# A change to a kernel

A Trainium2 kernel in raw Bass. Each change is traced through the code before it is run; then its result is given, and at the end why.

## The inputs

From the reference program:

~~~python
kernel_name = 'mk_early_fusion_embed_d2_tok_img1024_r4_03e2ab'
~~~

The reference program's inputs, by name, type and shape:

~~~text
x: float32 [16, 256, 256, 1]
x_txt: int32 [16, 32]
L0_tok_Wa: float32 [1024, 1]
L0_tok_ba: float32 [1]
L0_tok_Wd1: float32 [3072, 3]
L0_tok_bd1: float32 [3]
L0_tok_Wd2: float32 [12288, 3]
L0_tok_bd2: float32 [3]
L0_tok_Wd3: float32 [49152, 3]
L0_tok_bd3: float32 [3]
L0_txt_weight: float32 [50257, 256]
L0_txt_lora_A: float32 [50257, 8]
L0_txt_lora_B: float32 [8, 256]
L0_attn_Wq: float32 [256, 1024]
L0_attn_bq: float32 [1024]
L0_attn_Wk: float32 [256, 1024]
L0_attn_bk: float32 [1024]
L0_attn_Wv: float32 [256, 1024]
L0_attn_bv: float32 [1024]
L0_attn_Wo: float32 [1024, 256]
L0_attn_bo: float32 [256]
L0_ffn_g1: float32 [256]
L0_ffn_Wq: float32 [256, 256]
L0_ffn_Wdkv: float32 [256, 128]
L0_ffn_Wuk: float32 [128, 256]
L0_ffn_Wuv: float32 [128, 256]
L0_ffn_Wo: float32 [256, 256]
L0_ffn_g2: float32 [256]
L0_ffn_gate_w: float32 [256, 8]
L0_ffn_w1: float32 [8, 256, 512]
L0_ffn_w2: float32 [8, 512, 256]
L1_attn_U: float32 [256, 32]
L1_ffn_gate_w: float32 [256, 16]
L1_ffn_gate_b: float32 [16]
L1_ffn_ew1: float32 [16, 256, 512]
L1_ffn_ew3: float32 [16, 256, 512]
L1_ffn_ew2: float32 [16, 512, 256]
L1_ffn_sw1: float32 [2, 256, 512]
L1_ffn_sw3: float32 [2, 256, 512]
L1_ffn_sw2: float32 [2, 512, 256]
~~~

## The kernel

This version passes the check below. Parts that the changes do not touch are left out, as marked.

~~~python
from contextlib import ExitStack
import concourse.bass as bass
import numpy as np
from concourse import mybir
ALU = mybir.AluOpType
ACT = mybir.ActivationFunctionType
AX = mybir.AxisListType
F32 = mybir.dt.float32
F32R = mybir.dt.float32r
BF16 = mybir.dt.bfloat16
I32 = mybir.dt.int32
B, IMG, TXT, D = 16, 256, 32, 256
S = IMG + TXT
TR = 96
NJ = S // TR
NT = B * NJ
NTOK = B * S
KD = D // 128
LN_EPS, RMS_EPS = 1e-5, 1e-6
BANK = 512
NEG = -1e30
class Tally:
    def __init__(self, sem, per, ahead=0):
        self.sem, self.per, self.ahead = sem, per, ahead
    def now(self, b, n):
        assert isinstance(b, int) or self.ahead + n > 0
        return b * self.per + (self.ahead + n)
    def before(self, b, n):
        assert self.ahead + n > self.per
        return b * self.per + (self.ahead + n - self.per)
# ... lines 31 to 36 left out
        self.eng, self.sem, self.n = eng, sem, 0
# ... lines 38 to 42 left out
    def __init__(self, eng, sem, per, ahead=0):
# ... lines 44 to 53 left out
def slot(b, j=None):
    return bass.ds(b * NJ, NJ) if j is None else bass.ds(b * NJ + j, 1)
# ... lines 56 to 59 left out
def split_high(act, to, src):
    return act.activation(to, src, ACT.Copy)
# ... lines 62 to 69 left out
def stage_front(nc, A, keep, sem, sb, pb):
    ident = keep["ident"]
    h0 = keep["h0"]
    NI = B // 4
# ... lines 74 to 112 left out
    h0_img = h0.rearrange("(b s) d -> b s d", b=B)
    with nc.Block() as block:
# ... lines 115 to 146 left out
        def _(pool):
# ... lines 148 to 159 left out
            for q in range(4):
                rows = bass.IndirectOffsetOnAxis(ap=tok_id[:, q:q + 1], axis=0)
                pool.indirect_dma_start(lora[:, q], None, A["L0_txt_lora_A"], rows).then_inc(lora_in, 16)
                pool.indirect_dma_start(text[:, q], None, A["L0_txt_weight"], rows).then_inc(text_in, 16)
# ... lines 164 to 181 left out
        def _(dve):
            ch = Chain(dve, fdve)
            def analyse(src, rows, cols, lv, t):
                n = rows * cols // 2
                lo = low[:, 0:n].rearrange("p (r c) -> p r c", r=rows)
                hi = high[:, 0:n].rearrange("p (r c) -> p r c", r=rows)
                dve.tensor_tensor(lo, src[:, :, 0::2], src[:, :, 1::2], ALU.add)
                ch.link(dve.tensor_tensor(hi, src[:, :, 0::2], src[:, :, 1::2], ALU.subtract))
                to = [a.rearrange("p (r c) -> p r c", r=rows // 2)
# ... lines 191 to 218 left out
            ch.link(dve.tensor_tensor(z[:, :, :], p_sum[:, 0:NI * 10].rearrange("p (t n) -> p t n", n=10),
                                      bias[:, :].unsqueeze(1).to_broadcast([128, NI, 10]), ALU.add))
            bands = z[:, :, 0:9].rearrange("p t (l k) -> p t l k", k=3)
            ch.link(dve.tensor_reduce(zm[:, :, :], bands, AX.X, ALU.max))
            for t in range(NI):
                last = dve.tensor_tensor(z[:, t, 0:9].rearrange("p (l k) -> p l k", k=3),
                                         z[:, t, 0:9].rearrange("p (l k) -> p l k", k=3),
                                         zm[:, t].unsqueeze(2).to_broadcast([128, 3, 3]), ALU.subtract)
# ... lines 227 to 240 left out
            def synthesise(src, lv, t, dst, cols):
                n = 512 >> 2 * lv
                rows = n // cols
                v3 = lambda a: a.rearrange("p (r c) -> p r c", r=rows)
# ... lines 245 to 271 left out
class Heads:
    def __init__(self, nc, sem, sb, pb, name, n_heads, lead, pack, causal, split, use, ring):
        self.nh, self.lead, self.pack, self.causal, self.split, self.use, self.ring = n_heads, lead, pack, causal, split, use, ring
        self.gw = 128 // pack
        self.prob = sb(name + "_prob", [TR, 2, NJ, S], F32)
        self.prob_t = sb(name + "_prob_t", [TR, 2, 2 if split else 1, NJ, S], F32R if split else F32)
# ... lines 278 to 281 left out
        self.p_t = [self.p_t_all[:, kt] for kt in range(NJ)]
# ... lines 283 to 286 left out
        self.exp_done = Tally(sem(name + "_exp_done"), NJ * n)
# ... lines 288 to 293 left out
        self.weighted = Tally(sem(name + "_weighted"), n)
# ... lines 295 to 310 left out
    def pe_turn(self, pe, b, hd, ident):
        wait(pe, self.copied, b, self.na * hd)
        wait(pe, self.copied2, b, hd)
        for j in range(NJ):
            wait(pe, self.scaled, b, NJ * hd + j + 1)
            for kt in range(j + 1 if self.causal else NJ):
                mm = pe.transpose(self.p_t[kt][:, TR * j:TR * j + TR],
                                  self.prob[:, hd % 2, j, TR * kt:TR * kt + TR], ident[0:TR, 0:TR])
        mm.then_inc(self.turned.sem, 1)
    def pe_values(self, pe, b, hd, v):
        if hd % self.pack == 0:
            wait(pe, self.heads_out, b, hd // self.pack)
        at = self.gw * (hd % self.pack)
        for kt in range(NJ):
            n0 = TR * kt if self.causal else 0
            p = tuple(self.prob_t[:, hd % 2, part, kt, n0:S] for part in range(2 if self.split else 1))
            if kt == 0 and not self.split:
                wait(pe, self.copied, b, 2 * hd + 2)
            if kt == (0 if self.split else 2):
                wait(pe, self.copied2, b, hd + 1)
            if self.split:
                mm = matmul3(pe, self.p_o[:, n0:S], v(hd, kt), p, kt == 0 and hd % self.pack == 0,
                             kt == NJ - 1 and hd % self.pack == self.pack - 1)
            else:
                mm = pe.matmul(self.p_o[at:at + self.gw, n0:S], v(hd, kt), p[0], start=kt == 0, stop=kt == NJ - 1)
        mm.then_inc(self.weighted.sem, 1)
# ... lines 337 to 347 left out
    def act_exps(self, act, b, hd):
        wait(act, self.turned, b, hd - 1)
        for j in range(NJ):
# ... lines 351 to 353 left out
            act.activation(self.prob[:, hd % 2, j, 0:n], self.ring[u % len(self.ring)][0:TR, 0:n], ACT.Exp,
                           bias=self.neg_max[:, hd % 2, j:j + 1], accum_out=self.row_sum[:, hd % 2, j:j + 1])\
               .then_inc(self.exp_done.sem, 1)
    def act_scale(self, act, b, hd):
        wait(act, self.inv_done, b, hd + 1)
        for j in range(NJ):
            wait(act, self.exp_done, b, NJ * hd + j + 1)
            p = self.prob[:, hd % 2, j, 0:self.keys(j)]
            act.activation(p, p, ACT.Copy, scale=self.inv_sum[:, hd % 2, j:j + 1]).then_inc(self.scaled.sem, 1)
    def copies(self, eng, b, hd):
        wait(eng, self.turned, b, hd + 1)
        wait(eng, self.weighted, b, hd - 1)
    def act_copies(self, act, b, hd):
        self.copies(act, b, hd)
        if self.split:
            split_high(act, self.prob_t[:, hd % 2, 0], self.p_t_all[:, :, 0:S]).then_inc(self.copied.sem, 1)
            return
        for kt in range(self.na):
            n0 = TR * kt if self.causal else 0
            act.activation(self.prob_t[:, hd % 2, 0, kt, n0:S], self.p_t[kt][:, n0:S], ACT.Copy).then_inc(self.copied.sem, 1)
# ... lines 374 to 390 left out
    def dve_inverse(self, dve, b, hd):
        wait(dve, self.exp_done, b, NJ * hd + NJ)
# ... lines 393 to 400 left out
    def dve_copy(self, dve, b, hd):
        self.copies(dve, b, hd)
        if self.split:
            wait(dve, self.copied, b, hd + 1)
            split_low(dve, self.prob_t[:, hd % 2, 1], self.p_t_all[:, :, 0:S], self.prob_t[:, hd % 2, 0]).then_inc(self.copied2.sem, 1)
            return
        n0 = 2 * TR if self.causal else 0
        dve.tensor_copy(self.prob_t[:, hd % 2, 0, 2, n0:S], self.p_t[2][:, n0:S]).then_inc(self.copied2.sem, 1)
    def dve_out(self, dve, b, hd, out):
        if hd % self.pack == self.pack - 1:
            to, bias = out(hd // self.pack)
            wait(dve, self.weighted, b, hd + 1)
# ... lines 413 to 484 left out
def at_first(tally, n):
    return n
def at_turn(b):
    return lambda tally, n: tally.now(b, n)
def stage_attention(nc, A, keep, sem, sb, pb):
# ... lines 490 to 492 left out
    KE = E // 128
# ... lines 494 to 502 left out
    xn = sb("xn", [TR, NJ, D], F32)
# ... lines 504 to 530 left out
    h_done = Tally(sem("h_done"), 2 * KE, 2 * KE)
    empties = {"q": lambda m: (q_low, m + 1), "k": lambda m: (k_low, m + 1), "v": lambda m: (v_low, m + 1),
               "s": lambda hd, j: (heads.exp_done, NJ * hd + j + 1), "o": lambda m, i: (h_done, 2 * m + i + 1),
# ... lines 534 to 541 left out
    turned_x = Tally(sem("turned_x"), KD, KD)
    xn_done = Tally(sem("xn_done"), NJ, NJ)
# ... lines 544 to 553 left out
    with nc.Block() as block:
# ... lines 555 to 577 left out
        def _(pool):
# ... lines 579 to 584 left out
            norm.pool_inverse(pool, eps, minus_half, at_first)
            with pool.Fori(0, B) as b:
                norm.pool_inverse(pool, eps, minus_half, at_turn(b))
        @block.scalar
        def _(act):
            for i, (name, w, k, scale) in enumerate(raws):
                act.wait_ge(raw_in[i % 2], 16 * (i // 2 + 1))
                act.activation(w[:, 0, k], raw[:, i % 2], ACT.Copy, scale=scale).then_inc(raw_high, 1)
            act.wait_ge(w_in, 16 * 5)
            act.activation(bq[:, :], bq[:, :], ACT.Copy, scale=HD ** -0.5).then_inc(bq_done, 1)
            act.wait_ge(bq_done, 1)
            act.wait_ge(q_zeroed, 1)
            def x_parts(at):
                for k in range(KD):
                    act.wait_ge(turned_x.sem, at(turned_x, k + 1))
# ... lines 600 to 611 left out
            def v_parts(m):
                def parts(act, b):
                    wait(act, v_full, b, m + 1)
                    wait(act, heads.weighted, b, 2 * m - 2)
# ... lines 616 to 619 left out
            x_parts(at_first)
# ... lines 621 to 625 left out
            extra[X_AT] = join(extra[X_AT], lambda act, b: x_parts(at_turn(b)))
            with act.Fori(0, B) as b:
                heads.act_steps(act, b, extra)
        @block.tensor
        def _(pe):
            parts = lambda t, *at: tuple(t[(slice(None), p, *at)] for p in range(2))
            def turn_x(at, claim):
                pe.wait_ge(xn_done.sem, at(xn_done, NJ))
                for k in range(KD):
                    if claim:
                        claim(at_use("x", k))
                    for j in range(NJ):
                        mm = pe.transpose(ring.bank(at_use("x", k))[:, TR * j:TR * j + TR], xn[:, j, 128 * k:128 * k + 128],
                                          ident[0:TR, 0:TR])
                    mm.then_inc(turned_x.sem, 1)
# ... lines 641 to 663 left out
            turn_x(at_first, None)
# ... lines 665 to 675 left out
            def values(b):
                def parts(hd, kt):
                    if hd % 2 == 0 and kt == 0:
                        wait(pe, v_low, b, hd // 2 + 1)
                    return tuple(v[:, hd // 2 % 2, p, kt, hd % 2:hd % 2 + 2] for p in range(2))
# ... lines 681 to 703 left out
            wait(pe, heads.exp_done, -1, NJ * (NH + LEAD + 1))
            for t in (q_low, k_low, v_low):
                wait(pe, t, -1, KE + LEAD // 2 + 1)
            extra[X_AT] = join(extra[X_AT], lambda pe, b: turn_x(at_turn(b), lambda u: ring.claim(pe, b, u)))
            with pe.Fori(0, B) as b:
# ... lines 709 to 712 left out
        def _(dve):
            dve.wait_ge(h_in[0], 16)
            dve.sem_inc(h_done.sem, h_done.ahead)
            def prepare(tile, at):
                norm.dve_stats(dve, tile, at)
                norm.dve_apply(dve, tile, lambda j: xn[:, j:j + 1], at, xn_done)
# ... lines 719 to 735 left out
            prepare(lambda j: h[:, j:j + 1], at_first)
# ... lines 737 to 747 left out
            x_parts(at_first)
# ... lines 749 to 759 left out
            def add(m):
                def parts(dve, b):
                    wait(dve, h_done, b, 2 * m)
                    for i, tiles in enumerate(halves):
# ... lines 764 to 767 left out
                        dve.tensor_tensor(to, part, to, ALU.add).then_inc(h_done.sem, 1)
                return parts
            next_tile = lambda b: lambda j: h[:, slot(b + 1, j)]
# ... lines 771 to 776 left out
            extra[X_AT] = join(extra[X_AT], lambda dve, b: x_parts(at_turn(b)))
            late = {hd: add(m) for hd, m in out_at.items()}
            late[6] = lambda dve, b: norm.dve_stats(dve, next_tile(b), at_turn(b))
            late[8] = lambda dve, b: norm.dve_apply(dve, next_tile(b), lambda j: xn[:, j:j + 1], at_turn(b), xn_done)
            with dve.Fori(0, B) as b:
                heads.dve_steps(dve, b, out, extra, late)
def stage_latent(nc, A, keep, sem, sb, pb):
    h, rows, ident, logits = keep["h"], keep["rows"], keep["ident"], keep["logits0"]
    NH, HD, HP = 16, 16, 32
    KE = NH * HP // 128
    NE = 8
# ... lines 788 to 795 left out
    gate = sb("gate0", [128, KD, NE], F32)
# ... lines 797 to 811 left out
    c_t = sb("c_t", [128, S], F32)
# ... lines 813 to 826 left out
        for n, at in (("q", q_at), ("k", k_at), ("v", v_at)):
# ... lines 828 to 840 left out
    logits_done = Tally(sem("logits_done"), 1, 1)
    r_t_done = Tally(sem("r_t_done"), KD, KD)
    empties = {"q": lambda m: (q_done, m + 1), "k": lambda m: (k_done, m + 1), "v": lambda m: (v_done, m + 1),
               "s": lambda hd, j: (heads.exp_done, NJ * hd + j + 1), "o": lambda j: (x1_done, j + 1),
               "t": lambda k: (t_t_done, k + 1), "g": lambda _: (logits_done, 1), "c": lambda _: (c_done, 2),
# ... lines 846 to 856 left out
    xn_done = Tally(sem("lxn_done"), NJ, NJ)
# ... lines 858 to 861 left out
    h_done = Tally(sem("lh_done"), 1)
# ... lines 863 to 868 left out
    with nc.Block() as block:
        @block.sync
        def _(sp):
# ... lines 872 to 875 left out
            sp.dma_start(gate[:, :, :], rows_of(A["L0_ffn_gate_w"])).then_inc(w_in, 16)
# ... lines 877 to 883 left out
        def _(pool):
# ... lines 885 to 896 left out
            prepare(at_first)
            with pool.Fori(0, B) as b:
                prepare(at_turn(b))
# ... lines 900 to 902 left out
                pool.tensor_tensor(h[:, slot(b)], h[:, slot(b)], rows[:, slot(b)], ALU.add).then_inc(h_done.sem, 1)
                pool.wait_ge(h_done.sem, h_done.now(b, 1))
                pool.wait_ge(t_done.sem, t_done.now(b, NJ))
                pool.sem_inc(pool_seen, 1)
                pool.tensor_tensor(rows[:, slot(b)], t_rows[:, :, :], zero[:, :, :], ALU.add).then_inc(rows_done.sem, 1)
        @block.scalar
        def _(act):
# ... lines 910 to 915 left out
            def copies(n, dst, full, done, at, scale=None):
                for k in range(KD):
                    act.wait_ge(full.sem, at(full, k + 1))
                    src = ring.bank(at_use(n, k))[:, 0:S]
                    if scale is None:
                        act.activation(dst[:, k], src, ACT.Copy).then_inc(done.sem, 1)
                    else:
                        act.activation(dst[:, k], src, ACT.Identity, scale=scale[:, k:k + 1]).then_inc(done.sem, 1)
            def q_copies(m):
                def copy(act, b):
                    wait(act, q_full, b, m + 1)
                    for i in range(4):
                        r = slice(HP * i, HP * i + HP)
                        ins = act.activation(q_t[r, 4 * (m % KE) + i], ring.bank(at_use("q", m))[r, 0:S], ACT.Copy, scale=HD ** -0.5)
                    ins.then_inc(q_done.sem, 1)
                return copy
            mean_squares(lambda j: rows[:, j:j + 1], mean_sq, at_first, xn_done, sq_done)
            act.wait_ge(w_in, 16 * 11)
            copies("r", r_t, turned_r, r_t_done, at_first, g1)
# ... lines 935 to 940 left out
            late = {9: lambda act, b: mean_squares(lambda j: rows[:, slot(b + 1, j)], mean_sq, at_turn(b), xn_done, sq_done),
                    R_AT: lambda act, b: copies("r", r_t, turned_r, r_t_done, at_turn(b), g1),
                    O_AT + 1: lambda act, b: mean_squares(lambda j: rows[:, slot(b, j)], mean_sq2, at_turn(b), x1_done, sq2_done),
                    T_AT: lambda act, b: copies("t", t_t, turned_t, t_t_done, at_now(b))}
            with act.Fori(0, B) as b:
                heads.act_steps(act, b, extra, late)
        @block.tensor
        def _(pe):
            def turn(src, src_done, full, n, at, b=-1):
                pe.wait_ge(src_done.sem, at(src_done, NJ))
                for k in range(KD):
                    u = at_use(n, k)
                    if not isinstance(b, int):
                        ring.claim(pe, b, u)
                    for j in range(NJ):
                        mm = pe.transpose(ring.bank(u)[:, TR * j:TR * j + TR], src[:, j, 128 * k:128 * k + 128],
                                          ident[0:TR, 0:TR])
                    mm.then_inc(full.sem, 1)
            def claim(pe, b, u):
                if not isinstance(b, int):
                    ring.claim(pe, b, u)
                elif order[u][0] == "s":
                    wait(pe, heads.exp_done, b, NJ * order[u][1])
# ... lines 964 to 970 left out
            def project_q(m):
                def project(pe, b):
                    u = at_use("q", m)
                    claim(pe, b, u)
                    m4 = 4 * (m % KE)
                    for k in range(KD):
                        mm = pe.matmul(ring.bank(u)[:, 0:S], wq[:, k, m4:m4 + 4], r_t[:, k], start=k == 0, stop=k == KD - 1)
                    mm.then_inc(q_full.sem, 1)
                return project
            def project_k(m):
                def project(pe, b):
                    wait(pe, c_done, b, 2)
                    u = at_use("k", m)
                    claim(pe, b, u)
                    m4 = 4 * (m % KE)
                    pe.matmul(ring.bank(u)[:, 0:S], wuk[:, m4:m4 + 4], c_t[:, :], start=True, stop=True).then_inc(k_full.sem, 1)
                return project
            def project_v(m):
                def project(pe, b):
                    u = at_use("v", m)
                    claim(pe, b, u)
                    m4 = 4 * (m % KE)
                    for j in range(NJ):
                        mm = pe.matmul(ring.bank(u)[0:TR, 128 * j:128 * j + 128], c_t[:, TR * j:TR * j + TR], wuv[:, m4:m4 + 4],
                                       start=True, stop=True)
                    mm.then_inc(v_full.sem, 1)
                return project
# ... lines 998 to 1005 left out
            def router(pe, b):
# ... lines 1007 to 1009 left out
                for j in range(NJ):
                    for k in range(KD):
                        mm = pe.matmul(ring.bank(u)[0:TR, NE * j:NE * j + NE], t_t[:, k, TR * j:TR * j + TR], gate[:, k],
# ... lines 1013 to 1021 left out
            def values(b):
                def part(hd, kt):
                    if hd % 4 == 0 and kt == 0:
                        wait(pe, v_done, b, hd // 4 + 1)
                    return v[:, kt, HP * (hd % NH):HP * (hd % NH) + HP]
# ... lines 1027 to 1029 left out
            turn(xr, xr_done, turned_r, "r", at_first)
# ... lines 1031 to 1035 left out
            for m in range(KE, 2 * KE):
                for project, done in ((project_q, q_done), (project_k, k_done), (project_v, v_done)):
                    project(m)(pe, -1)
# ... lines 1039 to 1041 left out
            wait(pe, heads.exp_done, -1, NJ * (NH + LEAD + 1))
            extra = {}
            for hd in range(LEAD, NH + LEAD):
                extra[hd] = join(*[project(at[hd]) for project, at in ((project_q, q_at), (project_k, k_at), (project_v, v_at)) if hd in at])
            late = {R_AT: lambda pe, b: turn(xr, xr_done, turned_r, "r", at_turn(b), b), C_AT: project_c, O_AT: result,
                    T_AT: lambda pe, b: turn(t_rows, t_done, turned_t, "t", at_now(b), b), G_AT: router}
            with pe.Fori(0, B) as b:
                heads.pe_steps(pe, b, ring.claim, q(b), keys, values(b), ident, masks, extra, late)
        @block.vector
        def _(dve):
            dve.sem_inc(x1_done.sem, x1_done.ahead)
            dve.sem_inc(logits_done.sem, logits_done.ahead)
            def prepare(tile, row, at):
                norm.dve_stats(dve, tile, at)
                norm.dve_apply(dve, tile, row, at, xn_done)
# ... lines 1057 to 1064 left out
            prepare(lambda j: h[:, j:j + 1], lambda j: rows[:, j:j + 1], at_first)
            prepare2(lambda j: rows[:, j:j + 1], at_first)
# ... lines 1067 to 1071 left out
            def c_copy(dve, b):
                wait(dve, c_full, b, 2)
                dve.tensor_copy(c_t[:, :], ring.bank(at_use("c", 0))[:, 0:S]).then_inc(c_done.sem, 1)
# ... lines 1075 to 1086 left out
            def add(dve, b):
                for j in range(NJ):
                    dve.wait_ge(out_full.sem, out_full.now(b, j + 1))
                    to = rows[:, slot(b, j)]
                    dve.tensor_tensor(to, ring.bank(at_use("o", j))[0:TR, 0:D].unsqueeze(1), to, ALU.add).then_inc(x1_done.sem, 1)
            def routed_rows(dve, b):
                dve.wait_ge(rms2.done.sem, rms2.done.now(b, 1))
                for j in range(NJ):
                    dve.scalar_tensor_tensor(out=t_rows[:, j:j + 1], in0=rows[:, slot(b, j)], scalar=rms2.inv[:, j:j + 1],
                                             in1=g2[:, :].unsqueeze(1), op0=ALU.mult, op1=ALU.mult).then_inc(t_done.sem, 1)
            def logits_copy(dve, b):
                dve.wait_ge(gated.sem, gated.now(b, 1))
                dve.tensor_copy(logits[:, slot(b)], ring.bank(at_use("g", 0))[0:TR, 0:NJ * NE].rearrange("p (j e) -> p j e", e=NE))\
                   .then_inc(logits_done.sem, 1)
            next_tile = lambda b: lambda j: h[:, slot(b + 1, j)]
            next_row = lambda b: lambda j: rows[:, slot(b + 1, j)]
# ... lines 1103 to 1113 left out
            late = {7: lambda dve, b: norm.dve_stats(dve, next_tile(b), at_turn(b)),
                    8: lambda dve, b: norm.dve_apply(dve, next_tile(b), next_row(b), at_turn(b), xn_done),
                    10: lambda dve, b: prepare2(next_row(b), at_turn(b)),
                    O_AT: add, T_AT: routed_rows, G_AT: logits_copy}
            with dve.Fori(0, B) as b:
                heads.dve_steps(dve, b, out, extra, late)
class Routing:
    def __init__(self, sem, sb, pb, name, n_experts, slots):
# ... lines 1122 to 1137 left out
        self.slot = slots
# ... lines 1139 to 1153 left out
    def dve_top2(self, dve, ch, scores):
        wide = lambda a: a.unsqueeze(2).to_broadcast([TR, NT, self.ne])
        rank = self.rank[:, :].unsqueeze(1).to_broadcast([TR, NT, self.ne])
        for i, (src, to) in enumerate(((scores, self.first), (self.work[:, :, :], self.second))):
            if i:
                ch.link(dve.scalar_tensor_tensor(out=self.work[:, :, :], in0=self.first[:, :, :], scalar=NEG, in1=scores,
# ... lines 1160 to 1193 left out
class Experts:
    def __init__(self, nc, sem, sb, pb, name, tile_rows, turns, per_set, gated, fixed=False):
# ... lines 1196 to 1208 left out
        self.p_x = [pb(f"{name}_p_x{k}", [128, BANK], F32) for k in range(2)]
# ... lines 1210 to 1271 left out
    def pe_turn(self, pe, b, i, ident):
# ... lines 1273 to 1276 left out
        for k in range(KD):
            for j in range(3):
                mm = pe.transpose(self.p_x[k][:, self.r * j:self.r * (j + 1)], self.x[:, u, j, k::2], ident[0:self.r, 0:self.r])
        mm.then_inc(self.turned.sem, 1)
    def act_x(self, act, b, i):
        act.wait_ge(self.turned.sem, 2 if b is None else self.turned.now(b, i))
        for k in range(KD):
            split_high(act, self.x_t[:, 0, k], self.p_x[k][:, 0:self.n]).then_inc(self.x_high.sem, 1)
    def dve_x(self, dve, b, i):
        for k in range(KD):
            dve.wait_ge(self.x_high.sem, k + 1 if b is None else self.x_high.now(b, 2 * (i - 1) + k + 1))
            split_low(dve, self.x_t[:, 1, k], self.p_x[k][:, 0:self.n], self.x_t[:, 0, k]).then_inc(self.x_low.sem, 1)
# ... lines 1289 to 1312 left out
    def dve_up(self, dve, b, i, c):
        if self.gated:
            dve.wait_ge(self.act_done.sem, self.act_done.now(b, 4 * i + c + 1))
            dve.wait_ge(self.y_full.sem, self.y_full.now(b, 3 * i))
            up, gate = self.p_u[c % 2][:, 0:self.n], self.act[:, c % 2]
            dve.tensor_tensor(self.hid[:, 0, c], up, gate, ALU.mult).then_inc(self.hid_high.sem, 1)
            dve.tensor_tensor(self.prod[:, c % 2], up, gate, ALU.mult).then_inc(self.prod_done.sem, 1)
# ... lines 1320 to 1326 left out
        now = not self.fixed and i % self.per_set == 0
# ... lines 1328 to 1334 left out
        now = not self.fixed and i % self.per_set == 0
# ... lines 1336 to 1361 left out
    def dve_add(self, dve, b, i, h, factor):
        for j in range(3):
# ... lines 1364 to 1366 left out
            dve.scalar_tensor_tensor(out=to, in0=self.p_y[n % 2][0:self.r, 0:D].unsqueeze(1), scalar=factor, in1=to,
# ... lines 1368 to 1375 left out
def pool_scatter(pool, slots, rows, dram, limit, done, done_slots):
    if done_slots:
        pool.wait_ge(done_slots[0], done_slots[1])
    for t in range(NT):
        for i in range(2):
            pool.indirect_dma_start(dram, bass.IndirectOffsetOnAxis(ap=slots[:, i, t:t + 1], axis=0), rows[:, t], None,
# ... lines 1382 to 1406 left out
def stage_experts0(nc, A, keep, sem, sb, pb):
    rows, ident, logits = keep["rows"], keep["ident"], keep["logits0"]
    NE, R = 8, 128
# ... lines 1410 to 1430 left out
    with nc.Block() as block:
        @block.gpsimd
        def _(pool):
# ... lines 1434 to 1440 left out
            pool_scatter(pool, rt.slot, rows, xs, SLOTS0 - 1, scattered, (slots_done, 1))
# ... lines 1442 to 1449 left out
        def _(dve):
# ... lines 1451 to 1454 left out
            rt.dve_top2(dve, ch, logits[:, 0:NT])
# ... lines 1456 to 1459 left out
            ch.link(dve.tensor_tensor(filled[:, :, :], rt.until[:, NT - 1].unsqueeze(2).to_broadcast([128, NE, MOST]),
                                      bound[:, :].unsqueeze(1).to_broadcast([128, NE, MOST]), ALU.is_gt))
# ... lines 1462 to 1465 left out
            ch.link(dve.tensor_tensor(rt.place[:, :, :], rt.place[:, :, :],
                                      start[0:TR].unsqueeze(1).to_broadcast([TR, NT, NE]), ALU.add))
            for i, chosen in enumerate((rt.first, rt.second)):
                rt.dve_take(dve, ch, rt.place[:, :, :], chosen, rt.slot_f[:, i])
            dve.tensor_copy(rt.slot[:, :, :], rt.slot_f[:, :, :]).then_inc(slots_done, 1)
            ch.link(dve.tensor_tensor(passed[:, :, :], chunk_id[:, :].unsqueeze(2).to_broadcast([128, NC + 2, NE]),
                                      chunks_until[:, :].unsqueeze(1).to_broadcast([128, NC + 2, NE]), ALU.is_ge))
# ... lines 1473 to 1479 left out
    with ExitStack() as inner:
# ... lines 1481 to 1486 left out
        with nc.Block() as block:
            @block.sync
            def _(sp):
                ex.sp_ahead(sp)
                ex.x_load(sp, None, 0, xs[0:N].rearrange("(j p) d -> p j d", p=R))
                with sp.Fori(0, ex.turns) as b:
# ... lines 1493 to 1498 left out
            @block.gpsimd
            def _(pool):
                def load(b, s):
                    u = s % 2
                    if b is None:
                        pool.tensor_copy(w_row_now[:, 0:1], w_row[:, 0:1]).then_inc(row_copied.sem, 1)
                        pool.wait_ge(row_copied.sem, 1)
                    else:
                        pool.tensor_copy(w_row_now[:, u:u + 1], w_row[:, bass.ds(b * 2 + s, 1)]).then_inc(row_copied.sem, 1)
                        pool.wait_ge(row_copied.sem, row_copied.now(b, s))
                    for p in ex.pieces:
                        ex.raw_free(pool, b, s, p)
                        if b is not None:
                            pool.sem_inc(rseen, 1)
                        pool.indirect_dma_start(ex.raw[p][:, :], None, weights[p],
                                                bass.IndirectOffsetOnAxis(ap=w_row_now[:, u:u + 1], axis=0))\
                            .then_inc(ex.raw_in[p].sem, 16)
                load(None, 0)
                with pool.Fori(0, ex.turns) as b:
                    for s in range(1, 3):
                        load(b, s)
                for p in ex.pieces:
                    pool.wait_ge(ex.raw_in[p].sem, ex.raw_in[p].now(ex.turns, 0))
            @block.scalar
            def _(act):
                ex.act_ahead(act)
                for p in ex.pieces:
                    ex.w_high_part(act, None, 0, p)
                ex.act_x(act, None, 0)
                with act.Fori(0, ex.turns) as b:
                    for i in range(2):
                        ex.act_chunk(act, b, i)
            @block.tensor
            def _(pe):
                ex.pe_ahead(pe)
                ex.pe_turn(pe, None, 0, ident)
                with pe.Fori(0, ex.turns) as b:
                    for i in range(2):
                        ex.pe_up(pe, b, i)
                        ex.pe_turn(pe, b, i + 1, ident)
                        ex.pe_down(pe, b, i)
            @block.vector
            def _(dve):
                ex.dve_ahead(dve)
                for p in ex.pieces:
                    ex.w_low_part(dve, None, 0, p)
                ex.dve_x(dve, None, 0)
                with dve.Fori(0, ex.turns) as b:
                    for i in range(2):
                        ex.dve_chunk(dve, b, i)
                        ex.dve_out(dve, b, i)
def stage_distance(nc, A, keep, sem, sb, pb):
    h, rows, ident, logits = keep["h"], keep["rows"], keep["ident"], keep["logits1"]
    R, NE = 32, 16
    u3 = sb("u3", [128, KD, 3, R], F32)
    gate = sb("gate1", [128, KD, NE], F32)
    minus_half = sb("minus_half5", [TR, NJ], F32)
    eps = sb("ln_eps5", [TR, NJ], F32)
    zero = sb("zero5", [TR, NJ, D], F32)
    xn = sb("dxn", [TR, NJ, D], F32)
    xc = sb("dxc", [TR, NJ, D], F32)
    x_t = sb("dx_t", [128, KD, S], F32)
    c_t = sb("dc_t", [128, KD, S], F32)
    q_t = sb("dq_t", [3 * R, S], F32)
    k_t = sb("dk_t", [3 * R, S], F32)
    prob = sb("dprob", [TR, NJ, S], F32)
    prob_t = sb("dprob_t", [TR, NJ, S], F32)
    neg_max = sb("dneg_max", [TR, NJ], F32)
    row_sum = sb("drow_sum", [TR, NJ], F32)
    inv_sum = sb("dinv_sum", [TR, NJ], F32)
    p_s = [pb(f"dp_s{j}", [TR, BANK], F32) for j in range(NJ)]
    p_t = [pb(f"dp_t{j}", [TR, BANK], F32) for j in range(NJ)]
    p_x = [pb(f"dp_x{k}", [128, BANK], F32) for k in range(KD)]
    cb = Combine(sem, sb, "cb0", keep["slots0"], keep["weight0"], ahead=1)
    norm = Norm(sem, sb, "ln5", ahead=1)
    norm_c = Norm(sem, sb, "ln6", ahead=0)
    xn_done, xc_done = Tally(sem("dxn_done"), NJ, NJ), Tally(sem("dxc_done"), NJ)
    turned_x, turned_c = Tally(sem("dturned_x"), 1, 1), Tally(sem("dturned_c"), 1, 1)
    kept_x, kept_c = Tally(sem("dkept_x"), 1, 1), Tally(sem("dkept_c"), 1, 1)
    x_t_done, c_t_done = Tally(sem("dx_t_done"), KD, KD), Tally(sem("dc_t_done"), KD, KD)
# ... lines 1579 to 1585 stand in the diff
    with nc.Block() as block:
        @block.sync
        def _(sp):
            for i in range(3):
                sp.dma_start(u3[:, :, i], rows_of(A["L1_attn_U"])).then_inc(w_in, 16)
            sp.dma_start(gate[:, :, :], rows_of(A["L1_ffn_gate_w"])).then_inc(w_in, 16)
        @block.gpsimd
        def _(pool):
            pool.memset(minus_half[:, :], -0.5).then_inc(consts, 1)
            pool.memset(eps[:, :], LN_EPS).then_inc(consts, 1)
            pool.memset(zero[:, :, :], 0.0).then_inc(consts, 1)
            pool.wait_ge(consts, 5)
            pool.sem_inc(kept_c.sem, kept_c.ahead)
            def keep_rows(src, src_done, to, done, at):
                pool.wait_ge(src_done.sem, at(src_done, NJ))
                pool.sem_inc(pool_seen, 1)
                pool.tensor_tensor(to, src[:, :, :], zero[:, :, :], ALU.add).then_inc(done.sem, 1)
            cb.pool_gather(pool, 0, keep["ys"], 0)
            cb.pool_gather(pool, 1, keep["ys"], 1)
            norm.pool_inverse(pool, eps, minus_half, at_first)
            keep_rows(xn, xn_done, rows[:, 0:NJ], kept_x, at_first)
            for b in range(B):
                norm.pool_inverse(pool, eps, minus_half, at_turn(b))
                if b + 1 < B:
                    cb.pool_gather(pool, min(b + 2, B - 1), keep["ys"], b + 2)
                keep_rows(xn, xn_done, rows[:, slot(b + 1)], kept_x, at_turn(b))
                norm_c.pool_inverse(pool, eps, minus_half, at_now(b))
                keep_rows(xc, xc_done, rows[:, slot(b)], kept_c, at_now(b))
        @block.scalar
        def _(act):
            act.sem_inc(c_t_done.sem, c_t_done.ahead)
            act.sem_inc(logits_done.sem, logits_done.ahead)
            def project(at):
                act.wait_ge(turned_x.sem, at(turned_x, 1))
                for k in range(KD):
                    act.activation(x_t[:, k], p_x[k][:, 0:S], ACT.Copy).then_inc(x_t_done.sem, 1)
                act.wait_ge(y_full.sem, at(y_full, 1))
                act.activation(q_t[0:R, :], p_x[0][0:R, 0:S], ACT.Copy, scale=2.0).then_inc(y_done.sem, 1)
                act.activation(k_t[0:R, :], p_x[0][0:R, 0:S], ACT.Copy).then_inc(y_done.sem, 1)
                act.activation(q_t[R:2 * R, :], p_x[0][R:2 * R, 0:S], ACT.Square).then_inc(y_done.sem, 1)
                act.activation(k_t[2 * R:3 * R, :], p_x[0][2 * R:3 * R, 0:S], ACT.Square).then_inc(y_done.sem, 1)
            def exps(at):
                for j in range(NJ):
# ... lines 1629 to 1648 stand in the diff
            pe.sem_inc(turned_c.sem, turned_c.ahead)
            pe.sem_inc(weighted.sem, weighted.ahead)
            def turn(src, src_done, done, at):
                pe.wait_ge(src_done.sem, at(src_done, NJ))
                for k in range(KD):
                    for j in range(NJ):
                        mm = pe.transpose(p_x[k][:, TR * j:TR * j + TR], src[:, j, 128 * k:128 * k + 128], ident[0:TR, 0:TR])
                mm.then_inc(done.sem, 1)
            def project(at):
                pe.wait_ge(x_t_done.sem, at(x_t_done, KD))
                for k in range(KD):
                    mm = pe.matmul(p_x[0][0:3 * R, 0:S], u3[:, k], x_t[:, k], start=k == 0, stop=k == KD - 1)
                mm.then_inc(y_full.sem, 1)
            def scores(at):
                pe.wait_ge(y_done.sem, at(y_done, 4))
                for j in range(NJ):
                    pe.matmul(p_s[j][:, 0:S], q_t[:, TR * j:TR * j + TR], k_t[:, :], start=True, stop=True)\
# ... lines 1666 to 1697 stand in the diff
        def _(dve):
            def maxima(at):
                for j in range(NJ):
                    dve.wait_ge(scored.sem, at(scored, j + 1))
                    dve.tensor_reduce(neg_max[:, j:j + 1], p_s[j][:, 0:S], AX.X, ALU.max, negate=True)\
                       .then_inc(max_done.sem, 1)
            dve.memset(q_t[2 * R:3 * R, :], -1.0).then_inc(consts, 1)
            dve.memset(k_t[R:2 * R, :], -1.0).then_inc(consts, 1)
            cb.dve_add(dve, at_first, lambda j: h[:, j:j + 1], lambda i, j: cb.weight[:, i, j:j + 1])
            norm.dve_stats(dve, lambda j: h[:, j:j + 1], at_first)
            norm.dve_apply(dve, lambda j: h[:, j:j + 1], lambda j: xn[:, j:j + 1], at_first, xn_done)
            maxima(at_first)
            with dve.Fori(0, B) as b:
                cb.dve_add(dve, at_turn(b), lambda j: h[:, slot(b + 1, j)], lambda i, j: cb.weight[:, i, slot(b + 1, j)])
                dve.sem_inc(norm.stats_seen, 1)
                norm.dve_stats(dve, lambda j: h[:, slot(b + 1, j)], at_turn(b))
                dve.wait_ge(turned_x.sem, turned_x.before(b, 1))
                dve.wait_ge(kept_x.sem, kept_x.before(b, 1))
                norm.dve_apply(dve, lambda j: h[:, slot(b + 1, j)], lambda j: xn[:, j:j + 1], at_turn(b), xn_done)
                dve.wait_ge(exp_done.sem, exp_done.before(b, NJ))
                dve.reciprocal(inv_sum[:, :], row_sum[:, :]).then_inc(inv_done.sem, 1)
                dve.wait_ge(inv_done.sem, inv_done.now(b, 1))
                for j in range(NJ):
                    dve.wait_ge(weighted.sem, weighted.now(b, j + 1))
                    to = h[:, slot(b, j)]
                    dve.scalar_tensor_tensor(out=to, in0=p_t[j][:, 0:D].unsqueeze(1), scalar=inv_sum[:, j:j + 1], in1=to,
                                             op0=ALU.mult, op1=ALU.add).then_inc(h_done.sem, 1)
                maxima(at_turn(b))
                dve.wait_ge(h_done.sem, h_done.now(b, NJ))
                dve.sem_inc(norm_c.stats_seen, 1)
                norm_c.dve_stats(dve, lambda j: h[:, slot(b, j)], at_now(b))
                dve.wait_ge(turned_c.sem, turned_c.before(b, 1))
                dve.wait_ge(kept_c.sem, kept_c.before(b, 1))
                norm_c.dve_apply(dve, lambda j: h[:, slot(b, j)], lambda j: xc[:, j:j + 1], at_now(b), xc_done)
CAP = 720
LOWEST = -3.4028234663852886e38
def shared_expert(nc, A, keep, sem, e, pool_work, slots=None, weight=None):
    h, rows, ident = keep["h"], keep["rows"], keep["ident"]
    with ExitStack() as inner:
        sb = lambda name, shape, dt: inner.enter_context(nc.sbuf_tensor(name, shape, dt))
        pb = lambda name, shape, dt: inner.enter_context(nc.psum_tensor(name, shape, dt))
        ex = Experts(nc, sem, sb, pb, f"sh{e}", TR, B // 2, 1, True, fixed=True)
        cb = Combine(sem, sb, "cb1", slots, weight, 0) if slots is not None else None
        out_stored = sem(f"out_stored{e}")
        out = keep["out"].rearrange("b (j p) d -> p (b j) d", p=TR)
        with nc.Block() as block:
            @block.sync
            def _(sp):
                ex.x_load(sp, None, 0, rows[:, 0:NJ])
                for p, (name, k) in enumerate((("sw1", KD), ("sw3", KD), ("sw2", 4))):
                    sp.dma_start(ex.raw[p][:, :], A["L1_ffn_" + name][e].rearrange("(p k) n -> p (k n)", k=k)).then_inc(ex.raw_in[p].sem, 16)
                with sp.Fori(0, ex.turns) as b:
                    for i in range(2):
                        ex.x_load(sp, b, i + 1, rows[:, slot(b * 2 + i + 1)])
                    if cb:
                        for i in range(2):
                            sp.wait_ge(cb.added.sem, b * (4 * NJ) + 2 * NJ * (i + 1))
                            sp.dma_start(out[:, slot(b * 2 + i)], h[:, slot(b * 2 + i)]).then_inc(out_stored, 16)
                if cb:
                    sp.wait_ge(out_stored, 16 * B)
            @block.gpsimd
            def _(pool):
                if cb:
                    for b in range(B):
                        cb.pool_gather(pool, b, keep["ys"][0:SLOTS1], b)
                else:
                    pool_work(pool)
            @block.scalar
            def _(act):
                ex.act_ahead(act)
                for p in ex.pieces:
                    ex.w_high_part(act, None, 0, p)
                ex.act_x(act, None, 0)
                with act.Fori(0, ex.turns) as b:
                    for i in range(2):
                        ex.act_chunk(act, b, i)
            @block.tensor
            def _(pe):
                ex.pe_ahead(pe)
                ex.pe_turn(pe, None, 0, ident)
                with pe.Fori(0, ex.turns) as b:
# ... lines 1779 to 1783 left out
            def _(dve):
# ... lines 1785 to 1788 left out
                with dve.Fori(0, ex.turns) as b:
                    for i in range(2):
                        ex.dve_chunk(dve, b, i)
                        ex.dve_add(dve, b, i, lambda j: h[:, slot(b * 2 + i, j)], 0.5)
                        if cb:
                            dve.wait_ge(ex.y_done.sem, ex.y_done.now(b, 3 * i + 3))
                            at = lambda tally, n: b * (2 * tally.per) + (tally.per * i + n)
                            cb.dve_add(dve, at, lambda j: h[:, slot(b * 2 + i, j)], lambda c, j: weight[:, c, slot(b * 2 + i, j)])
def stage_experts1(nc, A, keep, sem, sb, pb):
    rows, ident, logits = keep["rows"], keep["ident"], keep["logits1"]
    xs, ys = keep["xs"], keep["ys"]
    NE, R = 16, 120
# ... lines 1801 to 1807 left out
    rdve, rseen, b_in, shifted, exp_done, slots_done, scattered = route_sem
    steps = 31
    with ExitStack() as inner:
# ... lines 1811 to 1831 left out
        with nc.Block() as block:
# ... lines 1833 to 1841 left out
            def _(act):
                act.wait_ge(shifted, 1)
                act.activation(score[:, :, :], score[:, :, :], ACT.Exp).then_inc(exp_done, 1)
            @block.tensor
            def _(pe):
# ... lines 1847 to 1851 left out
                with pe.Fori(0, steps) as b:
# ... lines 1853 to 1856 left out
            def _(dve):
                ch = Chain(dve, rdve)
                wide = lambda a: a.unsqueeze(2).to_broadcast(shape)
                each = lambda a: a.unsqueeze(1).to_broadcast(shape)
                lg = logits[:, 0:NT]
# ... lines 1862 to 1864 left out
                dve.wait_ge(exp_done, 1)
# ... lines 1866 to 1886 left out
                with dve.Fori(0, steps) as b:
# ... lines 1888 to 1921 left out
                ch.link(dve.tensor_copy(rt.slot[:, :, :], rt.slot_f[:, :, :]))
                ch.link(dve.tensor_scalar(gather_slot[:, :, :], rt.slot_f[:, :, :], float(SLOTS1 - 1), None, ALU.min))
    shared_expert(nc, A, keep, sem, 0, lambda pool: pool_scatter(pool, slots, rows, xs, SLOTS1 - 1, scattered, None))
    with ExitStack() as inner:
# ... lines 1926 to 1928 left out
        with nc.Block() as block:
            @block.sync
            def _(sp):
                ex.sp_ahead(sp)
                ex.x_load(sp, None, 0, xs[0:N].rearrange("(j p) d -> p j d", p=R))
                with sp.Fori(0, ex.turns) as b:
# ... lines 1935 to 1942 left out
            def _(pool):
                def load(b, s, e):
                    for p, (name, k) in enumerate((("ew1", KD), ("ew3", KD), ("ew2", 4))):
                        ex.raw_free(pool, b, s, p)
                        pool.sem_inc(rseen, 1)
                        pool.dma_start(ex.raw[p][:, :].unsqueeze(1),
                                       A["L1_ffn_" + name][e].rearrange("e (p k) n -> p e (k n)", k=k)).then_inc(ex.raw_in[p].sem, 16)
                load(None, 0, slice(0, 1))
                with pool.Fori(0, ex.turns - 1) as b:
# ... lines 1952 to 1958 left out
            def _(act):
# ... lines 1960 to 1963 left out
                with act.Fori(0, ex.turns) as b:
# ... lines 1965 to 1967 left out
            def _(pe):
                ex.pe_ahead(pe)
                ex.pe_turn(pe, None, 0, ident)
                with pe.Fori(0, ex.turns) as b:
# ... lines 1972 to 1976 left out
            def _(dve):
# ... lines 1978 to 1981 left out
                with dve.Fori(0, ex.turns) as b:
# ... lines 1983 to 1987 left out
def build(nc, A, out, debug=None):
    with ExitStack() as whole:
        def sem(name):
            return whole.enter_context(nc.semaphore(name))
        def big(name):
            return whole.enter_context(nc.sbuf_tensor(name, [TR, NT + NJ, D], F32))
        keep = {
            "ident": whole.enter_context(nc.sbuf_tensor("ident", [128, 128], F32)),
            "logits0": whole.enter_context(nc.sbuf_tensor("logits0", [TR, NT + NJ, 8], F32)),
            "logits1": whole.enter_context(nc.sbuf_tensor("logits1", [TR, NT + NJ, 16], F32)),
# ... lines 1998 to 2005 left out
        for n, stage in enumerate(STAGES):
# ... lines 2007 to 2009 left out
            if stage is stage_latent and "rows" not in keep:
                keep["rows"] = big("rows")
            with ExitStack() as here:
# ... lines 2013 to 2017 left out
                pb = lambda name, shape, dt: here.enter_context(nc.psum_tensor(name, shape, dt))
# ... lines 2019 to 2038 left out
def kernel(**inputs):
# ... lines 2040 to 2047 left out
    out = nc.dram_tensor("out_h", (B, S, D), F32, kind="ExternalOutput").ap()
    build(nc, A, out)
    return run_bass_kernel_spmd(nc, [arrays], core_ids=[0]).results[0]["out_h"]
~~~

## The check

Each version is built for the chip and then run in the instruction-level simulator with its race detector on. The run must end, and the outputs must be finite and agree with the reference within bounds. A version can fail by a data race, a semaphore race, a deadlock, NaN or inf, wrong values, a read of memory that it has not written, or a refusal by the build. The simulator fills memory that was never written with NaN and refuses most reads of bytes that still belong to an earlier tile.

## Change 1, to the kernel above

~~~diff
--- before.py
+++ after.py
@@ -1579,7 +1579,7 @@
     y_full, y_done = Tally(sem("dy_full"), 1, 1), Tally(sem("dy_done"), 4, 4)
     scored, max_done, exp_done = (Tally(sem("d" + n), NJ, NJ) for n in ("scored", "max_done", "exp_done"))
     inv_done, h_done = Tally(sem("dinv_done"), 1), Tally(sem("dh_done"), NJ)
-    turned_p, p_t_done = Tally(sem("dturned_p"), 1), Tally(sem("dp_t_done"), NJ)
+    turned_p, p_t_done = Tally(sem("dturned_p"), 1, 1), Tally(sem("dp_t_done"), NJ, NJ)
     weighted = Tally(sem("dweighted"), NJ, NJ)
     gated, logits_done = Tally(sem("dgated"), 1), Tally(sem("dlogits_done"), 1, 1)
     w_in, consts, pool_seen = sem("dist_w_in"), sem("dist_consts"), sem("dpool_seen")
@@ -1629,20 +1629,23 @@
                     act.wait_ge(max_done.sem, at(max_done, j + 1))
                     act.activation(prob[:, j], p_s[j][:, 0:S], ACT.Exp, bias=neg_max[:, j:j + 1],
                                    accum_out=row_sum[:, j:j + 1]).then_inc(exp_done.sem, 1)
+            def keep_turned(at):
+                act.wait_ge(turned_p.sem, at(turned_p, 1))
+                for j in range(NJ):
+                    act.activation(prob_t[:, j], p_t[j][:, 0:S], ACT.Copy).then_inc(p_t_done.sem, 1)
             project(at_first)
             exps(at_first)
+            keep_turned(at_first)
             with act.Fori(0, B) as b:
-                act.wait_ge(turned_p.sem, turned_p.now(b, 1))
-                for j in range(NJ):
-                    act.activation(prob_t[:, j], p_t[j][:, 0:S], ACT.Copy).then_inc(p_t_done.sem, 1)
                 project(at_turn(b))
                 act.wait_ge(inv_done.sem, inv_done.now(b, 1))
                 exps(at_turn(b))
+                keep_turned(at_turn(b))
                 act.wait_ge(turned_c.sem, turned_c.now(b, 1))
                 for k in range(KD):
                     act.activation(c_t[:, k], p_x[k][:, 0:S], ACT.Copy).then_inc(c_t_done.sem, 1)
                 act.wait_ge(gated.sem, gated.now(b, 1))
-                act.activation(logits[:, slot(b)], p_t[0][:, 0:NJ * NE].rearrange("p (j e) -> p j e", e=NE), ACT.Copy)\
+                act.activation(logits[:, slot(b)], p_x[1][0:TR, S:S + NJ * NE].rearrange("p (j e) -> p j e", e=NE), ACT.Copy)\
                    .then_inc(logits_done.sem, 1)
         @block.tensor
         def _(pe):
@@ -1666,32 +1669,39 @@
                       .then_inc(scored.sem, 1)
             pe.wait_ge(consts, 5)
             pe.wait_ge(w_in, 16 * 4)
-            turn(xn, xn_done, turned_x, at_first)
-            project(at_first)
-            scores(at_first)
-            with pe.Fori(0, B) as b:
-                pe.wait_ge(exp_done.sem, exp_done.before(b, NJ))
-                pe.wait_ge(logits_done.sem, logits_done.before(b, 1))
+            def turn_probs(at):
+                pe.wait_ge(exp_done.sem, at(exp_done, NJ))
                 for j in range(NJ):
                     for kt in range(NJ):
                         mm = pe.transpose(p_t[kt][:, TR * j:TR * j + TR], prob[:, j, TR * kt:TR * kt + TR], ident[0:TR, 0:TR])
                 mm.then_inc(turned_p.sem, 1)
+            def weigh(b, j):
+                for kt in range(NJ):
+                    mm = pe.matmul(p_t[j][:, 0:D].unsqueeze(1), prob_t[:, kt, TR * j:TR * j + TR], rows[:, slot(b, kt)],
+                                   start=kt == 0, stop=kt == NJ - 1)
+                mm.then_inc(weighted.sem, 1)
+            turn(xn, xn_done, turned_x, at_first)
+            project(at_first)
+            scores(at_first)
+            turn_probs(at_first)
+            with pe.Fori(0, B) as b:
+                pe.wait_ge(kept_x.sem, kept_x.before(b, 1))
+                pe.wait_ge(p_t_done.sem, p_t_done.before(b, NJ))
+                weigh(b, 0)
                 pe.wait_ge(c_t_done.sem, c_t_done.before(b, KD))
                 turn(xn, xn_done, turned_x, at_turn(b))
-                pe.wait_ge(kept_x.sem, kept_x.before(b, 1))
-                pe.wait_ge(p_t_done.sem, p_t_done.now(b, NJ))
-                for j in range(NJ):
-                    for kt in range(NJ):
-                        mm = pe.matmul(p_t[j][:, 0:D].unsqueeze(1), prob_t[:, kt, TR * j:TR * j + TR], rows[:, slot(b, kt)],
-                                       start=kt == 0, stop=kt == NJ - 1)
-                    mm.then_inc(weighted.sem, 1)
+                weigh(b, 1)
                 project(at_turn(b))
                 scores(at_turn(b))
+                weigh(b, 2)
+                pe.wait_ge(h_done.sem, h_done.now(b, NJ))
+                turn_probs(at_turn(b))
                 turn(xc, xc_done, turned_c, at_now(b))
                 pe.wait_ge(c_t_done.sem, c_t_done.now(b, KD))
+                pe.wait_ge(logits_done.sem, logits_done.before(b, 1))
                 for j in range(NJ):
                     for k in range(KD):
-                        mm = pe.matmul(p_t[0][:, NE * j:NE * j + NE], c_t[:, k, TR * j:TR * j + TR], gate[:, k],
+                        mm = pe.matmul(p_x[1][0:TR, S + NE * j:S + NE * j + NE], c_t[:, k, TR * j:TR * j + TR], gate[:, k],
                                        start=k == 0, stop=k == KD - 1)
                 mm.then_inc(gated.sem, 1)
         @block.vector
~~~

### Trace

1. Hunks in order.
- Tallies: `turned_p` becomes per 1, ahead 1; `p_t_done` becomes per 3, ahead 3.
- ACT: the copies of `p_t[j]` into `prob_t` become `keep_turned(at)`, run once before the loop and then after `exps(at_turn(b))`. The logits copy reads `p_x[1][0:TR, S:S + NJ * NE]` instead of `p_t[0]`.
- PE: `turn_probs` (transposes of `prob` into `p_t`) runs once before the loop and then late in each trip. `weigh(b, j)` is split over three places. The wait on `logits_done.before` moves from the top of the trip to just before the router matmuls, which now write `p_x[1]` columns 288 to 335.

2. Do the new tallies count correctly? Prologue: `exp_done` reaches 3, `turn_probs(at_first)` raises `turned_p` to 1, and `keep_turned(at_first)` raises `p_t_done` to 3.
- Trip 0: PE waits for `p_t_done.before(0, 3)` = 0+3+3-3 = 3. `turn_probs(at_turn(0))` waits for exp_done 6 and makes turned_p 2; ACT waits for `now(0, 1)` = 2 and makes p_t_done 6.
- Trip 7: PE waits for 24, and eight earlier sets of three give 24. Trip 15: PE waits for 48, and ACT ends on turned_p 17.
- No `sem_inc` of the ahead part is needed, because the first run supplies it.

3. Can `weigh(b, 0)` overtake its inputs? It follows `kept_x.before(b, 1)` = b+1, so Pool has finished `rows[:, slot(b)]`. It also follows `p_t_done` = 3b+3, which covers ACT's reads of all three `p_t` banks and its writes of all of `prob_t`. Writing p_t[0], p_t[1] and p_t[2] at different points of the trip is therefore safe against ACT.

4. Can DVE's read of `p_t[j]` meet a PE write? DVE waits for `weighted.now(b, j + 1)` = 3b+3+j+1, and the initial 3 still comes from `pe.sem_inc(weighted.sem, weighted.ahead)`. At trip 0, j=0 it waits for 4, which is `weigh(0, 0)`. Meanwhile PE may be writing p_t[1], another bank. The next writes of the same banks are `turn_probs(at_turn(b))`, after `pe.wait_ge(h_done.sem, h_done.now(b, NJ))` = 3b+3, when all three DVE reads are over.

5. `prob` and `prob_t` reuse. ACT's `exps(at_turn(b))` overwrites `prob`; the preceding `keep_turned` waited for the transposes that read it. `keep_turned(at_turn(b))` overwrites `prob_t` only after turned_p = b+2, which PE posts after `weigh(b, 2)`. The Trainium skill's TensorE page says matmuls start and complete in program order, so that increment covers the earlier reads.

6. Is there a cycle of waits? In trip 0, PE runs weigh 0, turns xn once xn_done is 6 (DVE gets there from turned_x 1 and kept_x 1), then weigh 1, project, scores, weigh 2. DVE takes the reciprocal from exp_done 3, adds the three tiles, then computes `maxima(at_turn(0))`. ACT needs inv_done 1 and max_done 4 to 6 for its exps. PE's h_done 3 comes before those maxima on DVE and its exp_done 6 after them. `turn(xc)` then needs xc_done 3, which DVE reaches from h_done and turned_c.before = 1. Every wait points to work that can proceed, and later trips repeat this.

7. Are the new router operands legal? `p_x[1]` is [128, 512] fp32, one 2 KiB bank. 288+48 = 336 columns fit, and partitions 0:96 match the output rows. Each group over k is closed before the next j. The transposes of xc in columns 0:287 have already been copied by ACT when `pe.wait_ge(c_t_done.sem, c_t_done.now(b, KD))` passes, so clearing written-bits in that bank does no harm.

8. When is ACT's logits read finished with the `p_x[1]` bank? ACT waits for `gated.now(b, 1)` and reads columns 288:336, then raises `logits_done`. PE goes straight from the router of trip b to trip b+1. With b=0:
- `kept_x.before(1, 1)` = 2: Pool's copy of the xn tile, already due.
- `p_t_done.before(1, 3)` = 6: posted by ACT's `keep_turned(at_turn(0))`, ahead of the logits copy in ACT's queue.
- `weigh(1, 0)` writes p_t[0].
- `c_t_done.before(1, 2)` = 4: posted by the c_t copies, also ahead of the logits copy.
- `turn(xn, ...)` waits for xn_done 9, then writes `p_x[0]` and `p_x[1]`.
None of these follows the logits copy on ACT.

9. Could xn_done 9 carry that order indirectly? DVE reaches it in trip 1 through `cb.dve_add`, the norm statistics, `turned_x.before(1, 1)` = 2 and `kept_x.before` = 2, then `norm.dve_apply`. Its printed trip 0 waits name turned_x.before, kept_x.before, exp_done 3, inv_done, weighted, scored, h_done, turned_c.before and kept_c.before. Pool's printed work waits on xn_done and xc_done. The bodies of `Combine` and `Norm` are left out, but their calls are handed neither `logits_done` nor `gated`. The only printed wait on `logits_done` is `pe.wait_ge(logits_done.sem, logits_done.before(b, 1))`, now after both turns of the trip. The first PE wait that follows the logits copy in ACT order is x_t_done in `project(at_turn(1))`, after the transposes of xn.

10. Do the two accesses touch each other? PE's transposes for k=1 write columns 0:287 on all 128 partitions; ACT reads columns 288:335 on partitions 0:95. The bytes are disjoint, so a late read would still see the right bytes. They share one bank and three quadrants, however. The Trainium skill's PSUM page says a TensorE write beside a ScalarE read in one bank and quadrant is a collision even at disjoint columns, with no arbitration, and that guarding must be by bank. Nothing orders the pair in trips 1 to 15. In trip 0, logits_done is only the initial 1, with no earlier read.

11. `turn(xc)` of trip b+1 also precedes the logits wait, but PE has by then seen x_t_done for that trip, which ACT posts after the previous logits copy. That later access closes; the xn transposes do not.

12. Weighing: tallies, score banks and waits hold, and the values would come out right. The fault is the unordered pair in the `p_x[1]` bank: ACT's logits copy of trip b against PE's xn transposes of trip b+1. Forecast: the race detector reports a PSUM bank conflict, first between trips 0 and 1. The doubt is that `weigh(b + 1, 0)` usually lets the short copy finish first, so a check based on overlap in time, or on bytes alone, would let it pass.

Verdict before the run: it fails with a data race (chance of passing: 20 in 100).

### Result

The version failed with a data race.

~~~text
PsumBankConflict: PSUM bank conflict (core 0): PE WRITE(dp_x1) and the earlier Activation READ(dp_x1) both use PSUM bank 7, partitions 0-31, and nothing orders them: the earlier instruction is Activation instruction #4819 and engine PE is only synchronized with Activation instructions through #4818.
Prior Instruction I-7208 : ACT Activation out=[dt.float32@logits1_set:R[Activation_tmp_7206][[816, 96], [1, 48]]] in=[dt.float32@dp_x1_set+288:[[512, 96], [1, 48]], 0, 1, 0] func=ActivationFunctionType.Copy  update:S[dlogits_done]++1
Current Instruction I-7290 :  PE Matmult out=[dt.float32@dp_x1_set:[[512, 128], [1, 96]]] in=[dt.float32@ident_set:[[128, 96], [1, 96]], dt.float32@dxn_set+128:[[768, 96], [1, 128]]] start_tensor_calc=True stop_tensor_calc=True is_transpose=True tile_size=(128, 128) tile_position=(0, 0) 
~~~

## Why change 1 failed

Another version passed the same check. Against the failing version:

~~~diff
--- before.py
+++ after.py
@@ -1689,6 +1689,7 @@
                 pe.wait_ge(p_t_done.sem, p_t_done.before(b, NJ))
                 weigh(b, 0)
                 pe.wait_ge(c_t_done.sem, c_t_done.before(b, KD))
+                pe.wait_ge(logits_done.sem, logits_done.before(b, 1))
                 turn(xn, xn_done, turned_x, at_turn(b))
                 weigh(b, 1)
                 project(at_turn(b))
@@ -1698,7 +1699,6 @@
                 turn_probs(at_turn(b))
                 turn(xc, xc_done, turned_c, at_now(b))
                 pe.wait_ge(c_t_done.sem, c_t_done.now(b, KD))
-                pe.wait_ge(logits_done.sem, logits_done.before(b, 1))
                 for j in range(NJ):
                     for k in range(KD):
                         mm = pe.matmul(p_x[1][0:TR, S + NE * j:S + NE * j + NE], c_t[:, k, TR * j:TR * j + TR], gate[:, k],
~~~

The message names a PE transpose writing `dp_x1` and an earlier Activation read of `dp_x1+288`, 48 columns on 96 partitions, with `update:S[dlogits_done]++1`: the logits copy.

Change 1 moved the router's output from `p_t[0]` to `p_x[1][0:TR, S:S + NJ * NE]`, the bank that the k=1 transposes of `turn(xn, xn_done, turned_x, at_turn(b))` fill. The wait on `logits_done.before(b, 1)` was moved from the top of the trip to a place after that turn.

In trip 1 PE has only waited for kept_x 2, p_t_done 6, c_t_done 4 and xn_done 9. The last ACT work these imply is the `c_t` copies, likely #4818; the logits copy follows as #4819. The printed `dxn_set+128` matches k=1, j=0.

The bytes are disjoint, columns 0–95 against 288–335, but the bank is shared. The message requires order per bank and partitions, and the PSUM page likewise asks for guarding by bank and quadrant. Before the change, the same wait at the top of the trip protected `p_t[0]`.

The repair puts the wait, value 2 in trip 1, before `turn(xn, ...)`, so the copy has completed; the later wait becomes redundant. This cures the order. The PSUM page says an overlap on trn2 raises `PSUM_COLLISION`, and colliding reads mostly return wrong data, so on a chip the logits would be at risk whenever the two overlap (not run).

The trace in hindsight. The forecast was right. Steps 8 to 10 decided it: kept_x 2, p_t_done 6, c_t_done 4 and xn_done 9 recount correctly, and none follows the logits copy.

Step 10's "a late read would still see the right bytes" and step 12's "the values would come out right" are false for overlapping accesses on a chip: the PSUM page, cited in step 10 itself, says colliding reads mostly get wrong data even at disjoint columns.

Step 9 relied on left-out bodies of `Combine` and `Norm`; the message confirms that no order came through them. Step 12's "usually lets the short copy finish first" was a guess; the result settles that the checker needs neither byte overlap nor chance timing. The message does not print the trip.

To carry over. When a result moves into spare columns of another PSUM bank, put a wait for its reader ahead of each other engine's first later access, read or write, to that bank and quadrant, unless something else already orders it, since disjoint columns do not separate two engines there.
